# A change to a kernel

A Trainium2 kernel in raw Bass. Each change is traced through the code before it is run; then its result is given, and at the end why.

## The inputs

From the reference program:

~~~python
kernel_name = 'mk_vit_tower_cls_d1_tok_img1024_r4_9b5d0f'
~~~

The reference program's inputs, by name, type and shape:

~~~text
x: float32 [32, 3, 64, 64]
cls_tok: float32 [1, 1, 256]
L0_tok_W: float32 [256, 768]
L0_tok_b: float32 [256]
L0_tok_pos_emb: float32 [16, 256]
L0_attn_Wq: float32 [256, 1024]
L0_attn_Wk: float32 [256, 256]
L0_attn_Wv: float32 [256, 256]
L0_attn_Wo: float32 [1024, 256]
L0_ffn_w_gate: float32 [1024, 256]
L0_ffn_w_up: float32 [1024, 256]
L0_ffn_w_down: float32 [256, 1024]
~~~

## The kernel

This version passes the check below. Parts that the changes do not touch are left out, as marked.

~~~python
from contextlib import ExitStack
import concourse.bass as bass
from concourse import mybir
ALU = mybir.AluOpType
ACT = mybir.ActivationFunctionType
F32 = mybir.dt.float32
BF16 = mybir.dt.bfloat16
AX_X = mybir.AxisListType.X
P = 128
B = 32
N = 16
S = N + 1
C = 256
CC = C // P
IN_FEAT = 768
FC = IN_FEAT // P
G, R, D = 4, 4, 64
HD = D // 2
INNER = 1024
IC = INNER // P
TOK = B * N
TILES = TOK // P
TI = P // N
PAIRS = TI // 2
HALF = TOK // 2
GK = G * S
EPS = 1e-5
MASKED = -1e30
# ... lines 29 to 34 stand in the diff
    with ExitStack() as ctx:
        def sb(name, shape, dt=F32):
            return ctx.enter_context(nc.sbuf_tensor(name, shape, dt))
        def sem(name):
            return ctx.enter_context(nc.semaphore(name))
        x_sb = sb("x_sb", [P, FC, TOK])
        wtok_sb = sb("wtok_sb", [P, FC, C])
        b_sb = sb("b_sb", [P, C])
        pos_sb = sb("pos_sb", [P, C])
        posb = sb("posb", [P, C])
        wq_sb = sb("wq_sb", [P, CC, R, 2, P])
        wk_sb = sb("wk_sb", [P, CC, 2, P])
        wv_sb = sb("wv_sb", [P, CC, C])
        wo_sb = sb("wo_sb", [P, 2, R, C])
        wo_sum = sb("wo_sum", [P, 2, C])
        raw = {n: sb(f"raw_{n}", [P, 2 * INNER]) for n in ("gate", "up", "down")}
        tern = {n: sb(f"tern_{n}", [P, 2 * INNER], BF16) for n in ("gate", "up", "down")}
# ... lines 52 to 55 left out
        eyeb = sb("eyeb", [P, P], BF16)
        ones = sb("ones", [P, P])
        mhalf = sb("mhalf", [P, 1])
        magic = sb("magic", [P, 2])
        h_sb = sb("h_sb", [P, TILES + 1, C])
# ... lines 61 to 63 left out
        rstd = sb("rstd", [P, TILES + 1, 2, 2])
# ... lines 65 to 70 left out
        v_sb = sb("v_sb", [P, TILES + 1, C])
        vb = sb("vb", [GK, B, C])
        vT = sb("vT", [P, 2])
        sc = sb("sc", [P, TILES, PAIRS * GK])
        ex = sb("ex", [P, TILES, PAIRS * GK])
        smax = sb("smax", [P, TILES, PAIRS * G])
        ssum = sb("ssum", [P, TILES, PAIRS * G])
        srec = sb("srec", [P, TILES, PAIRS * G])
        pT = sb("pT", [GK, 2, PAIRS * P])
        oT = sb("oT", [P, 2, 2, R, P])
        asum = sb("asum", [P, 4])
        wm = sb("wm", [P, 3])
# ... lines 83 to 88 stand in the diff
        xqT = sb("xqT", [P, 2, CC, P], BF16)
        sg = x_sb[:, 0:4, :].rearrange("p (a b) n -> p a (b n)", a=2)
        g2 = (x_sb[:, 4:6, :].rearrange("p a n -> p (a n)"),
              wtok_sb[:, 0:4, :].rearrange("p a n -> p (a n)"))
        g2m = rc[:, :, :, :].rearrange("p a j n -> p (a j n)")
        g2q = sb("g2q", [P, 2, INNER], BF16)
        g2T = sb("g2T", [P, 2, IC, P], BF16)
        o_sb = h_sb
        v_dram = nc.dram_tensor("v_scratch", [TOK + 1, C], F32, kind="Internal").ap()
        bank = [ctx.enter_context(nc.psum_tensor(f"bank{i}", [P, 512], F32)) for i in range(8)]
        bankb = [b[:, :].bitcast(BF16) for b in bank]
        ld_cls, ld_pos, ld_b, ld_eyef, ld_tab = (sem(n) for n in (
            "ld_cls", "ld_pos", "ld_b", "ld_eyef", "ld_tab"))
        ld_x = [sem(f"ld_x{c}") for c in range(FC)]
        ld_wk, ld_wv, ld_wo, ld_gate, ld_up, ld_down = (sem(n) for n in (
            "ld_wk", "ld_wv", "ld_wo", "ld_gate", "ld_up", "ld_down"))
# ... lines 105 to 111 left out
        dve_link, pool_link, act_link = sem("dve_link"), sem("pool_link"), sem("act_link")
        var_ready, rstd_ready, y_ready = sem("var_ready"), sem("rstd_ready"), sem("y_ready")
        yT_psum, yT_ready = sem("yT_psum"), sem("yT_ready")
        v_psum, v_ready = sem("v_psum"), sem("v_ready")
        kc_psum, kc_copied = sem("kc_psum"), sem("kc_copied")
        vT_psum, vT_ready = sem("vT_psum"), sem("vT_ready")
        proj_psum, proj_read, roped = sem("proj_psum"), sem("proj_read"), sem("roped")
        kcls_placed, k_rotated, k_placed = sem("kcls_placed"), sem("k_rotated"), sem("k_placed")
        abs_done, tot_psum, wm_ready, tern_ready = (sem(n) for n in (
            "abs_done", "tot_psum", "wm_ready", "tern_ready"))
        wscale_ready, lifted, rounded = sem("wscale_ready"), sem("lifted"), sem("rounded")
        wo_summed = sem("wo_summed")
        s_psum, s_read, smax_ready, shifted, exp_done = (sem(n) for n in (
            "s_psum", "s_read", "smax_ready", "shifted", "exp_done"))
        srec_ready, probs_ready, pT_psum, pT_ready = (sem(n) for n in (
            "srec_ready", "probs_ready", "pT_psum", "pT_ready"))
        o_psum, oT_ready, a_psum, h1_ready = (sem(n) for n in (
            "o_psum", "oT_ready", "a_psum", "h1_ready"))
        var2_ready, rstd2_ready, xq_ready, xqT_psum, xqT_ready = (sem(n) for n in (
            "var2_ready", "rstd2_ready", "xq_ready", "xqT_psum", "xqT_ready"))
        gu_psum, sg_ready, g2_ready, g2m_ready, g2q_ready, g2T_psum, g2T_ready = (sem(n) for n in (
            "gu_psum", "sg_ready", "g2_ready", "g2m_ready", "g2q_ready", "g2T_psum", "g2T_ready"))
        scale1_ready, scale2_ready = sem("scale1_ready"), sem("scale2_ready")
        d_psum, out_ready = sem("d_psum"), sem("out_ready")
        block = ctx.enter_context(nc.Block())
        def rows(t):
            return 1 if t == 0 else P
# ... lines 139 to 142 left out
        ALL = range(TILES + 1)
        PATCH = range(1, TILES + 1)
        @block.sync
        def _(sp):
            for c in range(FC):
                sp.dma_start(x_sb[:, c, :], xT[c]).then_inc(ld_x[c], 16)
                if c:
                    sp.dma_start(wtok_sb[:, c, :], w_tok[c]).then_inc(ld_x[c], 16)
            sp.dma_start(pos_sb[:, :], pos).then_inc(ld_pos, 16)
            sp.dma_start(wv_sb[:, :, :], wv).then_inc(ld_wv, 16)
            sp.dma_start(wk_sb[:, :, :, :], wk).then_inc(ld_wk, 16)
            sp.dma_start(cos_sb[:, :], cos_t).then_inc(ld_tab, 16)
            sp.dma_start(sin_sb[:, :], sin_t).then_inc(ld_tab, 16)
            sp.dma_start(mask_sb[:, :], mask_t).then_inc(ld_tab, 16)
            for c in range(2):
                sp.dma_start(wq_sb[:, :, 2 * c:2 * c + 2, :, :], wq[:, :, 2 * c:2 * c + 2, :, :])\
                    .then_inc(ld_wq[c], 16)
            sp.dma_start(wo_sb[:, :, :, :], wo).then_inc(ld_wo, 16)
            sp.dma_start(raw["gate"][:, :], w_gate).then_inc(ld_gate, 16)
            sp.dma_start(raw["up"][:, :], w_up).then_inc(ld_up, 16)
            sp.dma_start(raw["down"][:, :], w_down).then_inc(ld_down, 16)
            for t in ALL:
                sp.wait_ge(v_ready, t + 1)
                dst = v_dram[TOK:TOK + 1, :] if t == 0 else v_dram[(t - 1) * P:t * P, :]
                sp.dma_start(dst, v_sb[0:rows(t), t, :]).then_inc(v_stored, 16)
            sp.wait_ge(vb_zero, 2)
            sp.wait_ge(v_stored, 16 * (TILES + 1))
            vg = v_dram[0:TOK, :].rearrange("(b n) (g d) -> g n b d", n=N, g=G)
            for g in range(G):
                sp.dma_start(vb[g * S:g * S + 1, :, g * D:(g + 1) * D],
                             v_dram[TOK:TOK + 1, g * D:(g + 1) * D].unsqueeze(1)
                             .broadcast_to([1, B, D])).then_inc(vb_loaded[0], 16)
            for half in range(2):
                bs = slice(half * B // 2, (half + 1) * B // 2)
# ... lines 177 to 184 stand in the diff
                        .then_inc(stored, 16)
                else:
                    sp.dma_start(out[(t - 1) * TI:t * TI, 1:S, :], o_sb[:, t, :]).then_inc(stored, 16)
            sp.wait_ge(stored, 16 * (TILES + 1))
        @block.tensor
        def _(pe):
            def transpose_y(t):
                pe.wait_ge(y_ready, t + 1)
                if t >= 2:
                    pe.wait_ge(yT_ready, t - 1)
                n = rows(t)
                for c in range(CC):
                    last = nc.tensor.transpose(bank[4 + t % 2][:, c * P:c * P + n],
                                               y_sb[0:n, t % 2, c * P:(c + 1) * P], eyef[0:n, 0:n])
                last.then_inc(yT_psum, 1)
            def values(t):
                pe.wait_ge(yT_ready, t + 1)
                if t >= 2:
                    pe.wait_ge(v_ready, t - 1)
                if t == 3:
                    pe.wait_ge(kc_copied, 1)
                for c in range(CC):
                    last = nc.tensor.matmul(bank[6 + t % 2][0:rows(t), 0:C], yT[:, c, tcols(t)],
                                            wv_sb[:, c, :], start=c == 0, stop=c == CC - 1)
                last.then_inc(v_psum, 1)
            def project(s):
# ... lines 211 to 214 left out
                else:
                    pe.wait_ge(proj_read, s - 3)
                pe.wait_ge(yT_ready, 3 + 2 * half)
                for j in range(2):
                    for c in range(CC):
                        last = nc.tensor.matmul(bank[s % 4][:, j * HALF:(j + 1) * HALF], w[:, c, j, :],
                                                yT[:, c, half * HALF:(half + 1) * HALF],
                                                start=c == 0, stop=c == CC - 1)
                last.then_inc(proj_psum, 1)
            def scores(t):
# ... lines 225 to 233 left out
                for b in range(TI):
                    img, row = (t - 1) * TI + b, b % 2 * D
                    for j in range(2):
                        last = nc.tensor.matmul(
                            bank[4 + t % 2][row:row + D, b // 2 * GK:(b // 2 + 1) * GK],
                            qr[:, j, img, :, :].rearrange("p r n -> p (r n)"), kb[:, j, img, :],
                            start=j == 0, stop=j == 1)
                last.then_inc(s_psum, 1)
            def transpose_probs(t, free):
                pe.wait_ge(*free)
                pe.wait_ge(probs_ready, t)
                for pr in range(PAIRS):
# ... lines 246 to 264 stand in the diff
                            vb[:, (t - 1) * TI + b, gp * P:(gp + 1) * P],
                            pT[:, t % 2, b * D:(b + 1) * D], start=True, stop=True)
                    last.then_inc(o_psum, 1)
            def attend_out(t, free):
                pe.wait_ge(*free)
                if t == 0:
                    pe.wait_ge(wo_summed, 1)
                    pe.wait_ge(vT_ready, 1)
                    for gp in range(2):
                        last = nc.tensor.matmul(bank[7][0:1, 0:C], vT[:, gp:gp + 1], wo_sum[:, gp, :],
                                                start=gp == 0, stop=gp == 1)
                else:
                    for k in range(2 * R):
                        if k % R == 0:
                            pe.wait_ge(oT_ready, 2 * t - 1 + k // R)
                        last = nc.tensor.matmul(bank[7][:, 0:C], oT[:, t % 2, k // R, k % R, :],
# ... lines 281 to 346 stand in the diff
                                            wtok_sb[:, c, :], start=False, stop=c == FC - 1)
                last.then_inc(embedded, 1)
            pe.wait_ge(ld_wv, 16)
            values(0)
# ... lines 351 to 356 left out
            pe.wait_ge(v_ready, 2)
            for j in range(2):
                for c in range(CC):
                    last = nc.tensor.matmul(bank[7][:, j:j + 1], wk_sb[:, c, j, :],
                                            yT[:, c, TOK:TOK + 1], start=c == 0, stop=c == CC - 1)
            last.then_inc(kc_psum, 1)
# ... lines 363 to 369 left out
            pe.wait_ge(v_ready, 4)
            for gp in range(2):
                last = nc.tensor.transpose(bank[7][:, gp:gp + 1], v_sb[0:1, 0, gp * P:(gp + 1) * P],
                                           eyef[0:1, 0:1])
            last.then_inc(vT_psum, 1)
# ... lines 375 to 380 left out
            pe.wait_ge(vT_ready, 1)
            nc.tensor.matmul(bank[7][:, 0:3], ones[:, :], asum[:, 0:3], start=True, stop=True)\
                .then_inc(tot_psum, 1)
            scores(1)
# ... lines 385 to 426 stand in the diff
        def _(dve):
            links = [0]
            def link(ins):
                links[0] += 1
                ins.then_inc(dve_link, 1)
                dve.wait_ge(dve_link, links[0])
            def variance(t):
                n = rows(t)
                st = stats[0:n, t, 0, :]
                if t:
                    dve.wait_ge(embedded, t)
                    nc.vector.tensor_tensor(h_sb[:, t, :], bank[t - 1][:, 0:C], posb[:, :], ALU.add)\
                        .then_inc(h_ready, 1)
                    dve.wait_ge(h_ready, t)
                link(nc.vector.bn_stats(st[:, 0:6], h_sb[0:n, t, :]))
                link(nc.vector.bn_aggr(st[:, 6:8], st[:, 0:6]))
                nc.vector.tensor_scalar(rstd[0:n, t, 0, 0:1], st[:, 7:8], EPS, None, ALU.add)\
                    .then_inc(var_ready, 1)
            def norm1(t):
                n = rows(t)
                dve.wait_ge(rstd_ready, t + 1)
# ... lines 448 to 452 left out
            def rotate(s):
                dve.wait_ge(proj_psum, s + 1)
                if s >= 2 and combined(s - 2):
                    dve.wait_ge(roped, combined(s - 2))
                x = bank[s % 4][:, :].rearrange("p (a n) -> p a n", n=N)
                for dst, tab in ((rc, cos_sb), (rs, sin_sb)):
                    last = nc.vector.tensor_tensor(
                        dst[:, s % 2, :, :].rearrange("p j (b n) -> p (j b) n", n=N), x,
                        tab[:, :].unsqueeze(1).broadcast_to([P, 2 * HALF // N, N]), ALU.mult)
                last.then_inc(proj_read, 1)
                if s % (R + 1):
                    return
                half = s // (R + 1)
                dve.wait_ge(proj_read, s + 1)
                if half:
                    dve.wait_ge(k_placed, half)
                nc.vector.tensor_tensor(kr[:, 0, :], rc[:, s % 2, 0, :], rs[:, s % 2, 1, :],
                                        ALU.subtract)
                nc.vector.tensor_tensor(kr[:, 1, :], rs[:, s % 2, 0, :], rc[:, s % 2, 1, :],
                                        ALU.add).then_inc(k_rotated, 1)
            def mask_scores(t):
                dve.wait_ge(s_psum, t)
                v = sc[:, t - 1, :].rearrange("p (a k) -> p a k", k=S)
                nc.vector.tensor_tensor(
                    v, bank[4 + t % 2][:, 0:PAIRS * GK].rearrange("p (a k) -> p a k", k=S),
                    mask_sb[:, :].unsqueeze(1).broadcast_to([P, PAIRS * G, S]), ALU.add)\
                    .then_inc(s_read, 1)
                dve.wait_ge(s_read, t)
                nc.vector.tensor_reduce(smax[:, t - 1, :], v, AX_X, ALU.max).then_inc(smax_ready, 1)
            def sum_exps(t):
                dve.wait_ge(exp_done, t)
                link(nc.vector.tensor_reduce(ssum[:, t - 1, :],
# ... lines 485 to 547 stand in the diff
            def clip(i, half):
                v = tern[("gate", "up", "down")[i]][:, half * INNER:(half + 1) * INNER]
                dve.wait_ge(rounded, 2 * i + half + 1)
                nc.vector.tensor_scalar(v, v, 1.0, -1.0, ALU.min, ALU.max).then_inc(tern_ready, 1)
            nc.vector.memset(ones[:, :], 1.0).then_inc(ones_ready, 1)
            nc.vector.memset(mhalf[:, :], -0.5).then_inc(const_ready, 1)
            dve.wait_ge(ld_eyef, 16)
            nc.vector.tensor_copy(eyeb[:, :], eyef[:, :]).then_inc(const_ready, 1)
# ... lines 556 to 561 left out
            link(nc.vector.tensor_tensor(posb[:, :], pos_sb[:, :], b_sb[:, :], ALU.add))
# ... lines 563 to 573 left out
            nc.vector.tensor_copy(kcls[:, :], bank[7][:, 0:2]).then_inc(kc_copied, 1)
# ... lines 575 to 577 left out
            for j in range(2):
                for g in range(G):
                    ps = slice(g * HD, (g + 1) * HD)
                    last = nc.vector.tensor_copy(kb[ps, j, :, g * S],
                                                 kcls[ps, j:j + 1].broadcast_to([HD, B]))
            last.then_inc(kcls_placed, 1)
            rotate(2)
            dve.wait_ge(vT_psum, 1)
            nc.vector.tensor_copy(vT[:, :], bank[7][:, 0:2]).then_inc(vT_ready, 1)
            rotate(3)
            rotate(4)
            rotate(5)
            rotate(6)
            dve.wait_ge(tot_psum, 1)
            nc.vector.tensor_scalar(wm[:, :], bank[7][:, 0:3], 1.0 / (C * INNER), 1e-5,
                                    ALU.mult, ALU.max).then_inc(wm_ready, 1)
            dve.wait_ge(wm_ready, 1)
            nc.vector.reciprocal(wscale[:, :], wm[:, :]).then_inc(wscale_ready, 1)
# ... lines 596 to 634 stand in the diff
        def _(act):
            def copy_yT(t):
                act.wait_ge(yT_psum, t + 1)
                nc.scalar.copy(yT[:, :, tcols(t)],
                               bank[4 + t % 2][:, 0:C].rearrange("p (c n) -> p c n", c=CC)[:, :, 0:rows(t)])\
                    .then_inc(yT_ready, 1)
            def copy_v(t):
                act.wait_ge(v_psum, t + 1)
                nc.scalar.copy(v_sb[0:rows(t), t, :], bank[6 + t % 2][0:rows(t), 0:C])\
                    .then_inc(v_ready, 1)
            def place_keys(half):
                act.wait_ge(kb_zero, 1)
                act.wait_ge(k_rotated, half + 1)
                bs = slice(half * B // 2, (half + 1) * B // 2)
                for j in range(2):
                    for g in range(G):
                        ps = slice(g * HD, (g + 1) * HD)
# ... lines 652 to 669 stand in the diff
                    .then_inc(exp_done, 1)
            def copy_pT(t):
                act.wait_ge(pT_psum, t)
                if t >= 3:
                    act.wait_ge(o_psum, t - 2)
# ... lines 675 to 724 stand in the diff
            act.dma_start(b_sb[:, :], tok_b.broadcast_to([P, C])).then_inc(ld_b, 16)
            copy_yT(0)
            copy_v(0)
# ... lines 728 to 736 left out
            for i, (name, s) in enumerate((("gate", ld_gate), ("up", ld_up), ("down", ld_down))):
                act.wait_ge(s, 16)
                nc.scalar.activation(tern[name][:, :], raw[name][:, :], ACT.Abs,
                                     accum_out=asum[:, i:i + 1]).then_inc(abs_done, 1)
            place_keys(1)
# ... lines 742 to 782 stand in the diff
                half, r = divmod(s, R + 1)
                pool.wait_ge(proj_read, s + 1)
                a, b = rc[:, s % 2, :, :], rs[:, s % 2, :, :]
                bs = slice(half * B // 2, (half + 1) * B // 2)
                for j, left, right, op in ((0, a[:, 0, :], b[:, 1, :], ALU.subtract),
                                           (1, b[:, 0, :], a[:, 1, :], ALU.add)):
                    last = nc.gpsimd.tensor_tensor(
                        qr[:, j, bs, r - 1, :], left.rearrange("p (b n) -> p b n", n=N),
                        right.rearrange("p (b n) -> p b n", n=N), op)
                last.then_inc(roped, 1)
# ... lines 793 to 798 left out
            def normalise(t):
                pool.wait_ge(srec_ready, t)
                v = ex[:, t - 1, :].rearrange("p (a k) -> p a k", k=S)
# ... lines 802 to 850 stand in the diff
    import numpy as np
    inv = (1.0 / np.float32(10000.0) ** (np.arange(0, D, 2, dtype=np.float32) / np.float32(D)))
    ang = np.arange(1, S, dtype=np.float32)[None, :] * inv.astype(np.float32)[:, None]
# ... lines 854 to 859 left out
def kernel(**inputs):
# ... lines 861 to 865 left out
    lay = {
        "xT": a["x"].reshape(B, 3, 4, ps, 4, ps).transpose(1, 3, 5, 0, 2, 4).reshape(FC, P, TOK),
        "w_tok": a["L0_tok_W"].T.reshape(FC, P, C),
# ... lines 869 to 892 left out
~~~

## The check

Each version is built for the chip and then run in the instruction-level simulator with its race detector on. The run must end, and the outputs must be finite and agree with the reference within bounds. A version can fail by a data race, a semaphore race, a deadlock, NaN or inf, wrong values, a read of memory that it has not written, or a refusal by the build. The simulator fills memory that was never written with NaN and refuses most reads of bytes that still belong to an earlier tile.

## Change 1, to the kernel above

~~~diff
--- before.py
+++ after.py
@@ -29,6 +29,8 @@
 MAGIC = 1.5 * 2.0 ** 23
 QMAX = 127.0
 SCALE = float(D) ** -0.5
+ORDER = (1, 2, 0, 3, 4)
+BY_TILE = 3
 WARM = 9
 def build(nc, xT, w_tok, tok_b, pos, cls_tok, wq, wk, wv, wo, w_gate, w_up, w_down,
           cos_t, sin_t, mask_t, eye_f, out):
@@ -83,6 +85,7 @@
         wscale = sb("wscale", [P, 3])
         wdq = sb("wdq", [P, 3])
         q1 = sb("q1", [P, TILES + 1, 8])
+        gmax = sb("gmax", [P, TILES + 1, 2])
         dx = sb("dx", [P, 2, C])
         xm = sb("xm", [P, 2, C])
         xq = sb("xq", [P, 2, C], BF16)
@@ -177,8 +180,8 @@
                 for g in range(G):
                     sp.dma_start(vb[g * S + 1:(g + 1) * S, bs, g * D:(g + 1) * D],
                                  vg[g, :, bs, :]).then_inc(vb_loaded[1 + half], 16)
-            for t in ALL:
-                sp.wait_ge(out_ready, t + 1)
+            for k, t in enumerate(ORDER):
+                sp.wait_ge(out_ready, k + 1)
                 if t == 0:
                     sp.dma_start(out[:, 0:1, :].rearrange("b s c -> s b c"),
                                  o_sb[0:1, 0, :].unsqueeze(1).broadcast_to([1, B, C]))\
@@ -246,19 +249,19 @@
                     last = nc.tensor.transpose(bank[6][0:GK, pr * P:(pr + 1) * P],
                                                ex[:, t - 1, pr * GK:(pr + 1) * GK], eyef[:, :])
                 last.then_inc(pT_psum, 1)
-            def mix(t):
+            def mix(t, xq_before=0):
+                if xq_before:
+                    pe.wait_ge(xqT_ready, xq_before)
                 pe.wait_ge(pT_ready, t)
                 if t == 1:
                     pe.wait_ge(vb_loaded[0], 16 * G)
                 if t % 2:
                     pe.wait_ge(vb_loaded[1 + t // 2], 16 * G)
-                if t == 1:
-                    pe.wait_ge(proj_read, 10)
-                else:
-                    pe.wait_ge(oT_ready, 2 * t - 2)
-                if t >= 2:
-                    pe.wait_ge(xqT_ready, t - 1)
                 for gp in range(2):
+                    if t == 1:
+                        pe.wait_ge(proj_read, 9 + gp)
+                    else:
+                        pe.wait_ge(oT_ready, 2 * t - 3 + gp)
                     for b in range(TI):
                         last = nc.tensor.matmul(
                             bank[gp][:, b * D:(b + 1) * D],
@@ -281,66 +284,66 @@
                                                 wo_sb[:, k // R, k % R, :],
                                                 start=k == 0, stop=k == 2 * R - 1)
                 last.then_inc(a_psum, 1)
-            def transpose_xq(t):
-                pe.wait_ge(oT_ready, 2 * min(t + 1, TILES))
-                if t == TILES:
-                    pe.wait_ge(xqT_ready, t)
-                pe.wait_ge(xq_ready, t + 1)
-                n = rows(t)
+            def transpose_xq(k, free):
+                pe.wait_ge(*free)
+                pe.wait_ge(xq_ready, k + 1)
+                n = rows(ORDER[k])
                 for c in range(CC):
                     last = nc.tensor.transpose(bankb[0][:, c * P:c * P + n],
-                                               xq[0:n, t % 2, c * P:(c + 1) * P], eyeb[0:n, 0:n])
+                                               xq[0:n, k % 2, c * P:(c + 1) * P], eyeb[0:n, 0:n])
                 last.then_inc(xqT_psum, 1)
-            def gate_up(t):
-                pe.wait_ge(xqT_ready, t + 1)
-                if t == 0:
+            def gate_up(k):
+                n = rows(ORDER[k])
+                pe.wait_ge(xqT_ready, k + 1)
+                if k == 0:
                     pe.wait_ge(proj_read, 8)
                     pe.wait_ge(tern_ready, 4)
                 for half in range(2):
-                    if t:
-                        pe.wait_ge(g2_ready, 2 * t + half - 1)
+                    if k:
+                        pe.wait_ge(g2_ready, 2 * k + half - 1)
                     elif half:
                         pe.wait_ge(s_read, TILES)
                     for i, name in enumerate(("gate", "up")):
                         for c in range(CC):
                             col = c * INNER + half * 512
-                            last = nc.tensor.matmul(bank[2 + 2 * half + i][0:rows(t), :],
-                                                    xqT[:, t % 2, c, 0:rows(t)],
+                            last = nc.tensor.matmul(bank[2 + 2 * half + i][0:n, :],
+                                                    xqT[:, k % 2, c, 0:n],
                                                     tern[name][:, col:col + 512],
                                                     start=c == 0, stop=c == CC - 1)
                     last.then_inc(gu_psum, 1)
-            def transpose_g2(t, free):
+            def transpose_g2(k, free):
                 pe.wait_ge(*free)
-                n = rows(t)
+                n = rows(ORDER[k])
                 for half in range(2):
-                    pe.wait_ge(g2q_ready, 2 * t + half + 1)
+                    pe.wait_ge(g2q_ready, 2 * k + half + 1)
                     for c in range(half * IC // 2, (half + 1) * IC // 2):
                         last = nc.tensor.transpose(bankb[6][:, c * P:c * P + n],
-                                                   g2q[0:n, t % 2, c * P:(c + 1) * P], eyeb[0:n, 0:n])
-                last.then_inc(g2T_psum, 1)
-            def down(t, free):
+                                                   g2q[0:n, k % 2, c * P:(c + 1) * P], eyeb[0:n, 0:n])
+                    last.then_inc(g2T_psum, 1)
+            def down(k, free):
                 pe.wait_ge(*free)
-                if t == 0:
+                n = rows(ORDER[k])
+                if k == 0:
                     pe.wait_ge(tern_ready, 6)
                 for c in range(IC):
                     if c % (IC // 2) == 0:
-                        pe.wait_ge(g2T_ready, 2 * t + 1 + c // (IC // 2))
-                    last = nc.tensor.matmul(bank[7][0:rows(t), 0:C], g2T[:, t % 2, c, 0:rows(t)],
+                        pe.wait_ge(g2T_ready, 2 * k + 1 + c // (IC // 2))
+                    last = nc.tensor.matmul(bank[7][0:n, 0:C], g2T[:, k % 2, c, 0:n],
                                             tern["down"][:, c * C:(c + 1) * C],
                                             start=c == 0, stop=c == IC - 1)
                 last.then_inc(d_psum, 1)
             pe.wait_ge(ones_ready, 1)
             for _ in range(WARM):
                 nc.tensor.matmul(bank[7][:, 0:P], ones[:, :], ones[:, :], start=True, stop=True)
-            pe.wait_ge(ld_eyef, 16)
-            transpose_y(0)
-            for c in range(FC - 2):
+            for c in range(FC - BY_TILE):
                 pe.wait_ge(ld_x[c], 32)
                 for t in PATCH:
                     nc.tensor.matmul(bank[t - 1][:, 0:C], x_sb[:, c, tcols(t)], wtok_sb[:, c, :],
                                      start=c == 0, stop=False)
+            pe.wait_ge(ld_eyef, 16)
+            transpose_y(0)
             for t in PATCH:
-                for c in range(FC - 2, FC):
+                for c in range(FC - BY_TILE, FC):
                     if t == 1:
                         pe.wait_ge(ld_x[c], 32)
                     last = nc.tensor.matmul(bank[t - 1][:, 0:C], x_sb[:, c, tcols(t)],
@@ -385,42 +388,42 @@
             project(7)
             scores(2)
             project(8)
+            transpose_probs(1, (v_ready, TILES + 1))
             project(9)
-            transpose_probs(1, (v_ready, TILES + 1))
+            mix(1)
             scores(3)
-            mix(1)
-            attend_out(0, (wm_ready, 1))
+            transpose_probs(2, (pT_ready, 1))
+            pe.wait_ge(ld_wo, 16)
+            attend_out(1, (wm_ready, 1))
             scores(4)
-            pe.wait_ge(ld_wo, 16)
+            mix(2)
             pe.wait_ge(const_ready, 4)
-            attend_out(1, (h1_ready, 1))
-            transpose_xq(0)
+            transpose_xq(0, (oT_ready, 3))
+            attend_out(2, (h1_ready, 1))
             gate_up(0)
-            transpose_probs(2, (pT_ready, 1))
-            mix(2)
-            attend_out(2, (h1_ready, 2))
-            transpose_xq(1)
-            transpose_g2(0, (pT_ready, 2))
+            transpose_probs(3, (pT_ready, 2))
+            attend_out(0, (h1_ready, 2))
+            transpose_xq(1, (xqT_ready, 1))
+            mix(3, xq_before=2)
+            transpose_g2(0, (pT_ready, 3))
+            attend_out(3, (h1_ready, 3))
             gate_up(1)
-            transpose_probs(3, (g2T_ready, 2))
-            down(0, (h1_ready, 3))
-            mix(3)
-            attend_out(3, (out_ready, 1))
-            transpose_xq(2)
-            transpose_g2(1, (pT_ready, 3))
+            transpose_xq(2, (oT_ready, 5))
+            down(0, (h1_ready, 4))
+            transpose_probs(4, (g2T_ready, 2))
+            mix(4, xq_before=3)
             gate_up(2)
-            transpose_probs(4, (g2T_ready, 4))
-            down(1, (h1_ready, 4))
-            mix(4)
+            transpose_g2(1, (pT_ready, 4))
+            transpose_xq(3, (oT_ready, 7))
+            down(1, (out_ready, 1))
+            gate_up(3)
+            transpose_g2(2, (g2T_ready, 4))
             attend_out(4, (out_ready, 2))
-            transpose_xq(3)
-            transpose_g2(2, (pT_ready, 4))
-            gate_up(3)
             down(2, (h1_ready, 5))
-            transpose_xq(4)
             transpose_g2(3, (g2T_ready, 6))
+            down(3, (out_ready, 3))
+            transpose_xq(4, (xqT_ready, 4))
             gate_up(4)
-            down(3, (out_ready, 3))
             transpose_g2(4, (g2T_ready, 8))
             down(4, (out_ready, 4))
         @block.vector
@@ -485,63 +488,68 @@
                                              ex[:, t - 1, :].rearrange("p (a k) -> p a k", k=S),
                                              AX_X, ALU.add))
                 nc.vector.reciprocal(srec[:, t - 1, :], ssum[:, t - 1, :]).then_inc(srec_ready, 1)
-            def norm2(t):
+            def norm2(k):
+                t = ORDER[k]
                 n = rows(t)
                 st = stats[0:n, t, 1, :]
                 z = q1[0:n, t, :]
-                dve.wait_ge(a_psum, t + 1)
+                dve.wait_ge(a_psum, k + 1)
                 nc.vector.tensor_tensor(h_sb[0:n, t, :], bank[7][0:n, 0:C], h_sb[0:n, t, :], ALU.add)\
                     .then_inc(h1_ready, 1)
-                dve.wait_ge(h1_ready, t + 1)
+                dve.wait_ge(h1_ready, k + 1)
                 link(nc.vector.bn_stats(st[:, 0:6], h_sb[0:n, t, :]))
                 link(nc.vector.bn_aggr(st[:, 6:8], st[:, 0:6]))
                 nc.vector.tensor_scalar(rstd[0:n, t, 1, 0:1], st[:, 7:8], EPS, None, ALU.add)\
                     .then_inc(var2_ready, 1)
-                link(nc.vector.tensor_scalar(dx[0:n, t % 2, :], h_sb[0:n, t, :], st[:, 6:7], None,
+                link(nc.vector.tensor_scalar(dx[0:n, k % 2, :], h_sb[0:n, t, :], st[:, 6:7], None,
                                              ALU.subtract))
-                link(nc.vector.tensor_reduce(z[:, 0:1], dx[0:n, t % 2, :], AX_X, ALU.max,
+                link(nc.vector.tensor_reduce(z[:, 0:1], dx[0:n, k % 2, :], AX_X, ALU.max,
                                              apply_absolute_value=True))
-                dve.wait_ge(rstd2_ready, t + 1)
+                dve.wait_ge(rstd2_ready, k + 1)
                 r = rstd[0:n, t, 1, 1:2]
                 link(nc.vector.tensor_scalar(z[:, 1:2], z[:, 0:1], r, 1e-5, ALU.mult, ALU.max))
                 link(nc.vector.reciprocal(z[:, 2:3], z[:, 1:2]))
                 link(nc.vector.tensor_scalar(z[:, 3:4], z[:, 2:3], QMAX, r, ALU.mult, ALU.mult))
-                link(nc.vector.tensor_scalar(xm[0:n, t % 2, :], dx[0:n, t % 2, :], z[:, 3:4], MAGIC,
+                link(nc.vector.tensor_scalar(xm[0:n, k % 2, :], dx[0:n, k % 2, :], z[:, 3:4], MAGIC,
                                              ALU.mult, ALU.add))
-                if t >= 2:
-                    dve.wait_ge(xqT_psum, t - 1)
-                nc.vector.tensor_scalar(xq[0:n, t % 2, :], xm[0:n, t % 2, :], -MAGIC, None, ALU.add)\
+                if k >= 2:
+                    dve.wait_ge(xqT_psum, k - 1)
+                nc.vector.tensor_scalar(xq[0:n, k % 2, :], xm[0:n, k % 2, :], -MAGIC, None, ALU.add)\
                     .then_inc(xq_ready, 1)
                 nc.vector.tensor_scalar(z[:, 4:5], z[:, 1:2], wdq[0:n, 0:1], None, ALU.mult)
                 nc.vector.tensor_scalar(z[:, 5:6], z[:, 1:2], wdq[0:n, 1:2], None, ALU.mult)\
                     .then_inc(scale1_ready, 1)
-            def gate_product(t):
-                n = rows(t)
-                if t >= 2:
-                    dve.wait_ge(lifted, 6 + 2 * t - 2)
+            def gate_product(k):
+                n = rows(ORDER[k])
+                if k >= 2:
+                    dve.wait_ge(lifted, 6 + 2 * k - 2)
                 for half in range(2):
-                    dve.wait_ge(gu_psum, 2 * t + half + 1)
-                    dve.wait_ge(sg_ready, 2 * t + half + 1)
-                    nc.vector.tensor_tensor(g2[t % 2][0:n, half * 512:(half + 1) * 512],
-                                            bank[3 + 2 * half][0:n, :],
-                                            sg[0:n, t % 2, half * 512:(half + 1) * 512], ALU.mult)\
+                    dve.wait_ge(gu_psum, 2 * k + half + 1)
+                    dve.wait_ge(sg_ready, 2 * k + half + 1)
+                    g = g2[k % 2][0:n, half * 512:(half + 1) * 512]
+                    nc.vector.tensor_tensor(g, bank[3 + 2 * half][0:n, :],
+                                            sg[0:n, k % 2, half * 512:(half + 1) * 512], ALU.mult)\
                         .then_inc(g2_ready, 1)
-            def product_scale(t):
+                    dve.wait_ge(g2_ready, 2 * k + half + 1)
+                    last = nc.vector.tensor_reduce(gmax[0:n, k, half:half + 1], g, AX_X, ALU.max,
+                                                   apply_absolute_value=True)
+                link(last)
+            def product_scale(k):
+                t = ORDER[k]
                 n = rows(t)
                 z = q1[0:n, t, :]
                 z5 = z[:, 5:6]
-                dve.wait_ge(g2_ready, 2 * t + 2)
-                dve.wait_ge(scale1_ready, t + 1)
-                link(nc.vector.tensor_reduce(z[:, 0:1], g2[t % 2][0:n, :], AX_X, ALU.max,
-                                             apply_absolute_value=True))
+                dve.wait_ge(scale1_ready, k + 1)
+                link(nc.vector.tensor_tensor(z[:, 0:1], gmax[0:n, k, 0:1], gmax[0:n, k, 1:2], ALU.max))
                 link(nc.vector.tensor_scalar(z[:, 6:7], z[:, 0:1], z5, 1e-5, ALU.mult, ALU.max))
                 link(nc.vector.reciprocal(z[:, 2:3], z[:, 6:7]))
                 nc.vector.tensor_scalar(z[:, 3:4], z[:, 2:3], QMAX, z5, ALU.mult, ALU.mult)\
                     .then_inc(scale2_ready, 1)
                 link(nc.vector.tensor_scalar(z[:, 7:8], z[:, 6:7], wdq[0:n, 2:3], None, ALU.mult))
-            def finish(t):
+            def finish(k):
+                t = ORDER[k]
                 n = rows(t)
-                dve.wait_ge(d_psum, t + 1)
+                dve.wait_ge(d_psum, k + 1)
                 nc.vector.scalar_tensor_tensor(out=o_sb[0:n, t, :], in0=bank[7][0:n, 0:C],
                                                scalar=q1[0:n, t, 7:8], in1=h_sb[0:n, t, :],
                                                op0=ALU.mult, op1=ALU.add).then_inc(out_ready, 1)
@@ -596,39 +604,44 @@
             link(nc.vector.tensor_scalar(wdq[:, :], wm[:, :], 1.0 / QMAX, None, ALU.mult))
             mask_scores(1)
             rotate(7)
+            sum_exps(1)
+            mask_scores(2)
+            rotate(8)
             clip(0, 0)
-            mask_scores(2)
-            sum_exps(1)
-            rotate(8)
-            clip(0, 1)
             rotate(9)
             sum_exps(2)
+            clip(0, 1)
+            dve.wait_ge(ld_wo, 16)
+            link(nc.vector.tensor_tensor(wo_sum[:, :, :], wo_sb[:, :, 0, :], wo_sb[:, :, 1, :], ALU.add))
+            link(nc.vector.tensor_tensor(wo_sum[:, :, :], wo_sum[:, :, :], wo_sb[:, :, 2, :], ALU.add))
+            nc.vector.tensor_tensor(wo_sum[:, :, :], wo_sum[:, :, :], wo_sb[:, :, 3, :], ALU.add)\
+                .then_inc(wo_summed, 1)
+            mask_scores(3)
             clip(1, 0)
+            sum_exps(3)
             clip(1, 1)
-            mask_scores(3)
             norm2(0)
+            mask_scores(4)
             clip(2, 0)
-            mask_scores(4)
+            sum_exps(4)
             clip(2, 1)
-            sum_exps(3)
-            sum_exps(4)
             norm2(1)
             gate_product(0)
             product_scale(0)
             norm2(2)
+            norm2(3)
             gate_product(1)
+            product_scale(1)
             finish(0)
-            product_scale(1)
-            norm2(3)
             gate_product(2)
+            product_scale(2)
             finish(1)
-            product_scale(2)
+            gate_product(3)
+            product_scale(3)
             norm2(4)
-            gate_product(3)
             finish(2)
-            product_scale(3)
+            finish(3)
             gate_product(4)
-            finish(3)
             product_scale(4)
             finish(4)
         @block.scalar
@@ -652,18 +665,16 @@
                         last = nc.scalar.copy(kb[ps, j, bs, g * S + 1:(g + 1) * S],
                                               kr[ps, j, :].rearrange("p (b n) -> p b n", n=N))
                 last.then_inc(k_placed, 1)
-            def round_weights(i):
+            def lift_weights(i, half):
+                v = raw[("gate", "up", "down")[i]][:, half * INNER:(half + 1) * INNER]
+                nc.scalar.activation(v, v, ACT.Identity, scale=wscale[:, i:i + 1], bias=magic[:, 0:1])\
+                    .then_inc(lifted, 1)
+            def round_weights(i, half):
                 name = ("gate", "up", "down")[i]
-                for half in range(2):
-                    cols = slice(half * INNER, (half + 1) * INNER)
-                    nc.scalar.activation(raw[name][:, cols], raw[name][:, cols], ACT.Identity,
-                                         scale=wscale[:, i:i + 1], bias=magic[:, 0:1])\
-                        .then_inc(lifted, 1)
-                for half in range(2):
-                    cols = slice(half * INNER, (half + 1) * INNER)
-                    act.wait_ge(lifted, 2 * i + half + 1)
-                    nc.scalar.activation(tern[name][:, cols], raw[name][:, cols], ACT.Identity,
-                                         bias=magic[:, 1:2]).then_inc(rounded, 1)
+                cols = slice(half * INNER, (half + 1) * INNER)
+                act.wait_ge(lifted, 2 * i + half + 1)
+                nc.scalar.activation(tern[name][:, cols], raw[name][:, cols], ACT.Identity,
+                                     bias=magic[:, 1:2]).then_inc(rounded, 1)
             def exps(t):
                 act.wait_ge(shifted, t)
                 nc.scalar.activation(ex[:, t - 1, :], sc[:, t - 1, :], ACT.Exp, scale=SCALE)\
@@ -675,50 +686,51 @@
                 nc.scalar.copy(pT[:, t % 2, :], bank[6][0:GK, :]).then_inc(pT_ready, 1)
             def copy_oT(t):
                 if t >= 3:
-                    act.wait_ge(a_psum, t - 1)
+                    act.wait_ge(a_psum, ORDER.index(t - 2) + 1)
                 for gp in range(2):
                     act.wait_ge(o_psum, 2 * t - 1 + gp)
                     nc.scalar.copy(
                         oT[:, t % 2, gp, :, :].rearrange("p r (b n) -> p b r n", n=N),
                         bank[gp][:, :].rearrange("p (b r n) -> p b r n", r=R, n=N))\
                         .then_inc(oT_ready, 1)
-            def copy_xqT(t):
-                act.wait_ge(xqT_psum, t + 1)
-                if t >= 2:
-                    act.wait_ge(gu_psum, 2 * t - 2)
+            def copy_xqT(k):
+                act.wait_ge(xqT_psum, k + 1)
+                if k >= 2:
+                    act.wait_ge(gu_psum, 2 * k - 2)
+                n = rows(ORDER[k])
+                v = bankb[0][:, 0:C].rearrange("p (c n) -> p c n", c=CC)
+                nc.scalar.copy(xqT[:, k % 2, :, 0:n], v[:, :, 0:n]).then_inc(xqT_ready, 1)
+            def silu(k):
+                t = ORDER[k]
                 n = rows(t)
-                nc.scalar.copy(xqT[:, t % 2, :, 0:n],
-                               bankb[0][:, 0:C].rearrange("p (c n) -> p c n", c=CC)[:, :, 0:n])\
-                    .then_inc(xqT_ready, 1)
-            def silu(t):
-                n = rows(t)
-                act.wait_ge(scale1_ready, t + 1)
+                act.wait_ge(scale1_ready, k + 1)
                 for half in range(2):
-                    act.wait_ge(gu_psum, 2 * t + half + 1)
-                    if t >= 2:
-                        act.wait_ge(g2_ready, 2 * t + half - 3)
-                    nc.scalar.activation(sg[0:n, t % 2, half * 512:(half + 1) * 512],
+                    act.wait_ge(gu_psum, 2 * k + half + 1)
+                    if k >= 2:
+                        act.wait_ge(g2_ready, 2 * k + half - 3)
+                    nc.scalar.activation(sg[0:n, k % 2, half * 512:(half + 1) * 512],
                                          bank[2 + 2 * half][0:n, :], ACT.Silu,
                                          scale=q1[0:n, t, 4:5]).then_inc(sg_ready, 1)
-            def lift_product(t):
+            def lift_product(k):
+                t = ORDER[k]
                 n = rows(t)
-                act.wait_ge(scale2_ready, t + 1)
+                act.wait_ge(scale2_ready, k + 1)
                 for half in range(2):
                     cols = slice(half * 512, (half + 1) * 512)
-                    if t:
-                        act.wait_ge(g2q_ready, 2 * t + half - 1)
-                    nc.scalar.activation(g2m[0:n, cols], g2[t % 2][0:n, cols], ACT.Identity,
+                    if k:
+                        act.wait_ge(g2q_ready, 2 * k + half - 1)
+                    nc.scalar.activation(g2m[0:n, cols], g2[k % 2][0:n, cols], ACT.Identity,
                                          scale=q1[0:n, t, 3:4], bias=magic[0:n, 0:1])\
                         .then_inc(lifted, 1)
-            def copy_g2T(t):
-                act.wait_ge(g2T_psum, t + 1)
-                if t >= 2:
-                    act.wait_ge(d_psum, t - 1)
-                n = rows(t)
+            def copy_g2T(k):
+                act.wait_ge(g2T_psum, 2 * k + 2)
+                if k >= 2:
+                    act.wait_ge(d_psum, k - 1)
+                n = rows(ORDER[k])
                 v = bankb[6].rearrange("p (c n) -> p c n", c=IC)
                 for half in range(2):
                     cs = slice(half * IC // 2, (half + 1) * IC // 2)
-                    nc.scalar.copy(g2T[:, t % 2, cs, 0:n], v[:, cs, 0:n]).then_inc(g2T_ready, 1)
+                    nc.scalar.copy(g2T[:, k % 2, cs, 0:n], v[:, cs, 0:n]).then_inc(g2T_ready, 1)
             act.dma_start(wtok_sb[:, 0, :], w_tok[0]).then_inc(ld_x[0], 16)
             act.dma_start(eyef[:, :], eye_f).then_inc(ld_eyef, 16)
             act.dma_start(h_sb[0:1, 0, :], cls_tok).then_inc(ld_cls, 16)
@@ -742,41 +754,55 @@
             act.wait_ge(const_ready, 4)
             act.wait_ge(wscale_ready, 1)
             act.wait_ge(abs_done, 3)
-            round_weights(0)
+            lift_weights(0, 0)
             exps(1)
-            round_weights(1)
+            lift_weights(0, 1)
+            round_weights(0, 0)
+            round_weights(0, 1)
+            copy_pT(1)
             exps(2)
-            copy_pT(1)
-            round_weights(2)
+            lift_weights(1, 0)
+            lift_weights(1, 1)
             copy_oT(1)
+            round_weights(1, 0)
             exps(3)
+            copy_pT(2)
+            round_weights(1, 1)
+            lift_weights(2, 0)
+            lift_weights(2, 1)
             exps(4)
+            copy_oT(2)
+            round_weights(2, 0)
+            round_weights(2, 1)
             copy_xqT(0)
             silu(0)
-            copy_pT(2)
-            copy_oT(2)
+            copy_pT(3)
+            copy_xqT(1)
+            copy_oT(3)
             lift_product(0)
-            for t in range(2, TILES):
-                copy_xqT(t - 1)
-                copy_g2T(t - 2)
-                silu(t - 1)
-                copy_pT(t + 1)
-                copy_oT(t + 1)
-                lift_product(t - 1)
+            copy_g2T(0)
+            silu(1)
+            copy_xqT(2)
+            copy_pT(4)
+            copy_oT(4)
+            lift_product(1)
+            silu(2)
+            copy_g2T(1)
             copy_xqT(3)
+            lift_product(2)
+            silu(3)
             copy_g2T(2)
-            silu(3)
             lift_product(3)
+            copy_g2T(3)
             copy_xqT(4)
-            copy_g2T(3)
             silu(4)
             lift_product(4)
             copy_g2T(4)
         @block.gpsimd
         def _(pool):
-            def inv_std(t, i, ready, done):
+            def inv_std(t, i, ready, done, k):
                 n = rows(t)
-                pool.wait_ge(ready, t + 1)
+                pool.wait_ge(ready, k + 1)
                 nc.gpsimd.tensor_tensor(rstd[0:n, t, i, 1:2], rstd[0:n, t, i, 0:1], mhalf[0:n, :],
                                         ALU.pow).then_inc(done, 1)
             def combine(s):
@@ -802,49 +828,46 @@
                 nc.gpsimd.tensor_tensor(v, v, srec[:, t - 1, :].unsqueeze(2)
                                         .broadcast_to([P, PAIRS * G, S]), ALU.mult)\
                     .then_inc(probs_ready, 1)
-            def round_product(t):
-                n = rows(t)
-                if t >= 2:
-                    pool.wait_ge(g2T_psum, t - 1)
+            def inv_std2(k):
+                inv_std(ORDER[k], 1, var2_ready, rstd2_ready, k)
+            def round_product(k):
+                n = rows(ORDER[k])
                 for half in range(2):
                     cols = slice(half * 512, (half + 1) * 512)
-                    pool.wait_ge(lifted, 6 + 2 * t + half + 1)
-                    nc.gpsimd.tensor_scalar(g2q[0:n, t % 2, cols], g2m[0:n, cols], 1.0, -MAGIC,
+                    if k >= 2:
+                        pool.wait_ge(g2T_psum, 2 * k + half - 3)
+                    pool.wait_ge(lifted, 6 + 2 * k + half + 1)
+                    nc.gpsimd.tensor_scalar(g2q[0:n, k % 2, cols], g2m[0:n, cols], 1.0, -MAGIC,
                                             ALU.mult, ALU.add).then_inc(g2q_ready, 1)
             nc.gpsimd.memset(kb[:, :, :, :], 0.0).then_inc(kb_zero, 1)
             nc.gpsimd.memset(magic[:, 0:1], MAGIC).then_inc(const_ready, 1)
             nc.gpsimd.memset(magic[:, 1:2], -MAGIC).then_inc(const_ready, 1)
             pool.wait_ge(const_ready, 4)
-            inv_std(0, 0, var_ready, rstd_ready)
+            inv_std(0, 0, var_ready, rstd_ready, 0)
             nc.gpsimd.memset(vb[:, B // 2:B, :], 0.0).then_inc(vb_zero, 1)
             for t in PATCH:
-                inv_std(t, 0, var_ready, rstd_ready)
-            for s in (1, 2, 3, 4, 6, 7):
+                inv_std(t, 0, var_ready, rstd_ready, t)
+            for s in (1, 2, 3, 4, 6):
                 combine(s)
             shift(1)
+            combine(7)
+            normalise(1)
             shift(2)
-            normalise(1)
             combine(8)
             combine(9)
             normalise(2)
-            pool.wait_ge(ld_wo, 16)
-            steps = 0
-            for a, b in ((wo_sb[:, :, 0, :], wo_sb[:, :, 1, :]), (wo_sum, wo_sb[:, :, 2, :]),
-                         (wo_sum, wo_sb[:, :, 3, :])):
-                if steps:
-                    pool.wait_ge(pool_link, steps)
-                ins = nc.gpsimd.tensor_tensor(wo_sum[:, :, :], a[:, :, :], b[:, :, :], ALU.add)
-                steps += 1
-                ins.then_inc(pool_link if steps < 3 else wo_summed, 1)
             shift(3)
-            inv_std(0, 1, var2_ready, rstd2_ready)
+            normalise(3)
+            inv_std2(0)
             shift(4)
-            normalise(3)
             normalise(4)
-            inv_std(1, 1, var2_ready, rstd2_ready)
-            for t in range(2, TILES + 1):
-                round_product(t - 2)
-                inv_std(t, 1, var2_ready, rstd2_ready)
+            inv_std2(1)
+            inv_std2(2)
+            round_product(0)
+            inv_std2(3)
+            round_product(1)
+            round_product(2)
+            inv_std2(4)
             round_product(3)
             round_product(4)
 def shape_constants():
~~~

### Trace

1. Hunks in order.
- Constants: `ORDER = (1, 2, 0, 3, 4)`, `BY_TILE = 3`.
- New SBUF tensor `gmax` [P, 5, 2].
- Stores follow `ORDER`, waiting `out_ready` k+1.
- `mix`: per-`gp` waits on `proj_read`/`oT_ready`, optional `xqT_ready`; banks 0, 1.
- `transpose_xq`, `gate_up`, `transpose_g2`, `down` indexed by k; `g2T_psum` rises twice per k; the embed loop moves ahead of `transpose_y(0)`.
- PE schedule reordered, new `free` waits; banks 0, 6, 7.
- DVE `norm2`, `gate_product`, `product_scale`, `finish` by k; `gmax` written.
- DVE schedule reordered; `wo_sum` adds move from Pool to DVE.
- ACT: `round_weights` split into lift and round; copies by k.
- ACT schedule unrolled.
- Pool `inv_std` takes k.
- Pool `round_product` waits per half; schedule reordered; `wo_sum` block and its `ld_wo`, `pool_link` waits removed.

2. Embedding. FC=6: chunks 0..2 open banks 0..3 with `start=c == 0`; chunks 3..5 follow per tile, `ld_x[c]` awaited at t=1. `transpose_y(0)` writes bank 4 after `ld_eyef`; it needs `y_ready` 1, and `variance(0)` skips the `embedded` wait through `if t`. No cycle in the printed lines.

3. Order of `a_psum`. PE issues `attend_out` 1, 2, 0, 3, 4, equal to `ORDER`, so `norm2(k)` at `a_psum` k+1 reads tile `ORDER[k]`. `copy_oT(3)` waits `ORDER.index(1)+1` = 1, `copy_oT(4)` waits 2: the readers of `oT` slots 1 and 0. Correct.

4. Bank 7. Users in PE order with their `free` wait: attend 1 (`wm_ready` 1), attend 2 (`h1_ready` 1), attend 0 (2), attend 3 (3), down 0 (`h1_ready` 4), down 1 (`out_ready` 1), attend 4 (`out_ready` 2), down 2 (`h1_ready` 5), down 3 (`out_ready` 3), down 4 (4). Each wait is the DVE read of the previous writer.

5. Bank 6. `transpose_probs` 1..3 wait `v_ready` 5, `pT_ready` 1, 2; `transpose_g2(0)` `pT_ready` 3; `transpose_probs(4)` `g2T_ready` 2; `transpose_g2(1)` `pT_ready` 4; then `g2T_ready` 4, 6, 8. `copy_g2T(k)` waits `g2T_psum` 2k+2, both halves done. The chain is complete.

6. Bank 0. PE order: mix 1, mix 2, xq 0, xq 1, mix 3, xq 2, mix 4, xq 3, xq 4. `copy_oT(t)` raises `oT_ready` to 2t-1 after bank 0 and 2t after bank 1. `mix(1)` gp 0 waits `proj_read` 9 (project 8, 8%4=0), gp 1 waits 10 (bank 1). `mix(2)` waits `oT_ready` 1, 2. xq 0 waits `oT_ready` 3; xq 1 `xqT_ready` 1; mix 3 `xqT_ready` 2 and `oT_ready` 3, 4; xq 2 `oT_ready` 5; mix 4 `xqT_ready` 3 and 5, 6; xq 3 `oT_ready` 7; xq 4 `xqT_ready` 4. Does `copy_oT` gp 0 collide with gp 1 writes? Those go to bank 1.

7. Banks 2..5. `gate_up(0)` waits `proj_read` 8 and `s_read` 4. `gate_up(k)` half h waits `g2_ready` 2k+h-1, the product of k-1, itself behind `sg_ready`, so the silu read of banks 2/4 is covered. `scores` waits are left out.

8. `copy_pT(3)` waits only `o_psum` 1 of 2 for `mix(1)`'s `pT` slot. It also waits `pT_psum` 3, raised by a transpose issued after `mix(1)`; the Trainium skill page "PSUM — Partial Sum Buffer" states matmuls start and complete in program order. `copy_pT(4)` likewise follows `mix(2)`.

9. Deadlock walk, first part. ACT: lift(0,0), exps 1 (needs Pool `shift(1)` after `mask_scores(1)`), rounds give `rounded` 2, `copy_pT(1)` needs `normalise(1)`, after `combine(7)` and `sum_exps(1)`. DVE `rotate(9)` needs `project(9)`, after `transpose_probs(1)`, and `roped` from `combine(7)`: available. `mask_scores(3)` needs `scores(3)` after `mix(1)`. `clip(1,0)` needs `rounded` 3, after `copy_oT(1)`; `clip(1,1)` needs `rounded` 4, after `copy_pT(2)`, whose `normalise(2)` precedes `shift(3)`. `inv_std2(0)` follows `normalise(3)`, fed by `sum_exps(3)` ahead of `norm2(0)`. `exps(4)` needs `mask_scores(4)` after `norm2(0)`; `copy_oT(2)` follows; xq 0 then runs. `tern_ready` 4 precedes `gate_up(0)`, 6 precedes `down(0)`.

10. Second part. `norm2(1)` needs attend 2, issued before `gate_up(0)`, and `inv_std2(1)` after `normalise(4)`; `sum_exps(4)` stands earlier. `silu(0)` needs only `gate_up(0)`. `attend_out(0)` waits `h1_ready` 2. Pool `inv_std2(2)` needs `norm2(2)`, after `product_scale(0)`; `round_product(0)` needs `lift_product(0)`, after `copy_oT(3)` of `mix(3)`, issued before `transpose_g2(0)`. `norm2(3)` needs attend 3, then `inv_std2(3)`. `copy_g2T(0)`, `silu(1)` follow `gate_up(1)`. xq 2, down 0, `transpose_probs(4)`, `mix(4)` (`copy_xqT(2)` precedes `copy_pT(4)`), `gate_up(2)` with `g2_ready` 3, 4 proceed. `gate_product(2)` waits `lifted` 8; `lift_product(1)` precedes `silu(2)`. `down(1)` needs `copy_g2T(1)`; `finish(1)` precedes `gate_product(3)`. `transpose_g2(2)` needs `round_product(2)`, placed before `inv_std2(4)`. `attend_out(4)`, `norm2(4)`, down 2, `transpose_g2(3)`, down 3, xq 4 after `copy_g2T(3)` all resolve. No cycle.

11. Counters. `lifted`: six weight lifts, in order 0,0,1,1,2,2, all before `lift_product(0)`, so `2*i+half+1` and `6+2k+half+1` hold. `round_product(k)` waits `g2T_psum` 2k+half-3: k=2 gives 1, 2, the halves of slot 0's earlier transposes.

12. `gmax`. `gate_product(k)` writes both columns on rows 0:n, each reduce behind `g2_ready`. `link(last)` waits on the second reduce; is the first covered? The half-1 multiply, issued after it, is awaited through `g2_ready` 2k+2, and the page "VectorE: DVE Perf Modes" states one intervening DVE op removes the stale read. The reduce's read of `g2` precedes the rewrite at k+2 by several links. The max uses two SBUF inputs from partition 0.

13. `z[:, 0:1]` and `z[:, 3:4]` of tile t are rewritten after `scale1_ready` k+1, which follows their `norm2` uses. `finish(k)` reads `z[:, 7:8]` after its link. `finish` overwrites `h_sb` tile t after `norm2(k)`; the store waits `out_ready` k+1.

14. `wo_sum`. DVE waits `ld_wo` 16, links two adds, raises `wo_summed`; `attend_out(0)` waits on it. All operands are SBUF fp32.

15. Aliases. `g2m` lies on `rc`: `lift_product(0)` follows `copy_oT(3)`, hence `normalise(3)`, issued on Pool after `combine(9)`; that chain passes through later Pool completions over all partitions. `sg`, `g2` lie on `x_sb`, `wtok_sb`, read only by embedding matmuls that precede `gate_up(0)`. `xq` slot reuse waits `xqT_psum` k-1; `xqT` reuse waits `gu_psum` 2k-2; `g2T` reuse waits `d_psum` k-1. With slot 0 holding one row at k=2, every reader slices 0:n.

16. `mix(2)` reads images 8..15, first `vb` half, awaited at t=1; `mix(3)` waits `vb_loaded[2]`.

17. Forecast. No fault found. The riskiest new access is `transpose_xq(0)` writing bank 0 while `copy_oT(2)` still reads bank 1, closed by `(oT_ready, 3)`; next is the first `gmax` column, closed by `dve.wait_ge(g2_ready, ...)` and `link(last)`. The version should pass.

Verdict before the run: it passes the check (chance of passing: 77 in 100).

### Result

The version passed the check.

## Why change 1 passed

A near version failed with a data race:

~~~text
PsumBankConflict: PSUM bank conflict (core 0): PE WRITE(bank6) and the earlier Activation READ(bank6) both use PSUM bank 6, partitions 0-31, and nothing orders them: the earlier instruction is Activation instruction #65 and engine PE is only synchronized with Activation instructions through #64.
Prior Instruction I-1217 : ACT TensorCopy wait:S[g2T_psum]>=1 out=[dt.bfloat16@g2T_set:[[2048, 128], [1, 512]]] in=[dt.bfloat16@bank6_set:[[1024, 128], [1, 512]]]  update:S[g2T_ready]++1
[cut]
~~~

From that version to this one:

~~~diff
--- before.py
+++ after.py
@@ -724,4 +724,5 @@
                         .then_inc(lifted, 1)
             def copy_g2T(k):
+                act.wait_ge(g2T_psum, 2 * k + 2)
                 if k >= 2:
                     act.wait_ge(d_psum, k - 1)
@@ -730,5 +731,4 @@
                 for half in range(2):
                     cs = slice(half * IC // 2, (half + 1) * IC // 2)
-                    act.wait_ge(g2T_psum, 2 * k + half + 1)
                     nc.scalar.copy(g2T[:, k % 2, cs, 0:n], v[:, cs, 0:n]).then_inc(g2T_ready, 1)
             act.dma_start(wtok_sb[:, 0, :], w_tok[0]).then_inc(ld_x[0], 16)
~~~

The fragile place is bank 6. The change moved `last.then_inc(g2T_psum, 1)` inside the `half` loop of `transpose_g2`, so the semaphore now rises twice per k, first while half 1's transposes (`c` = 4..7) have still to write `bankb[6]`.

The near version waited `g2T_psum` `2 * k + half + 1` per half. At k=0, half 0, that is 1, the `wait:S[g2T_psum]>=1` of I-1217, which reads 512 bf16 columns of bank 6 into `g2T`. The message does not print the PE write; it is likely a half-1 transpose of `transpose_g2(0)`. That transpose waits only on `pT_ready` 3 and `g2q_ready` 2, and neither lies behind I-1217.

The columns are disjoint (0..511 against 512..1023), but `bankb[6]` is one 2 KiB bank. The rule comes from the Trainium skill page "PSUM — Partial Sum Buffer": two engines on one bank and quadrant at once collide, even at different addresses. The message agrees with it.

This version keeps `act.wait_ge(g2T_psum, 2 * k + 2)` ahead of both copies, so ScalarE reads only after all 8 transposes. The next PE write to the bank waits `g2T_ready` (2, 4, 6, 8). Before the change, one increment per tile with `act.wait_ge(g2T_psum, t + 1)` gave the same protection. Behaviour on the chip: not run.

The trace in hindsight. The forecast was right. Step 5 decided it: "`copy_g2T(k)` waits `g2T_psum` 2k+2, both halves done", though it did not state the bank rule, and step 17 ranked bank 0 and `gmax` as riskier. Step 10 is loose in two places: `silu(0)` also waits `scale1_ready` 1, which `norm2(0)` raises, and `copy_g2T(0)` waits on `transpose_g2(0)`, which PE issues before `gate_up(1)`; neither changes the verdict. The run settles, for the simulator only, the first `gmax` column (step 12) and the `g2m` on `rc` alias (step 15). Steps resting on left-out lines: 2 (prologue schedule), 7 (`scores` waits), 9 (`shift`, `combined`, `project` waits) and 15 (the `rc` declaration and the Pool chain).

To carry over. When a change splits one PSUM-producer increment into per-half increments, check whether both halves lie in the same bank and quadrant; if so, a PSUM reader on another engine must be ordered against the writes of the later half too, as here by waiting for the count of the last half, since disjoint columns of one bank and quadrant still collide.
